# A change to a kernel

A Trainium2 kernel in raw Bass. Each change is traced through the code before it is run; then its result is given, and at the end why.

## The inputs

From the reference program:

~~~python
kernel_name = 'mk_xattn_ffn_d1_seqx_r8_3dfa0d'
~~~

The reference program's inputs, by name, type and shape:

~~~text
x: float32 [8, 128, 256]
ctx_2048: float32 [8, 128, 256]
mask_SxS2_bc0: bool [128, 128]
mask_BxS2_bk0: bool [8, 128]
L0_xattn_Wq: float32 [256, 256]
L0_xattn_bq: float32 [256]
L0_xattn_Wk: float32 [64, 256]
L0_xattn_bk: float32 [64]
L0_xattn_Wv: float32 [64, 256]
L0_xattn_bv: float32 [64]
L0_xattn_Wo: float32 [256, 256]
L0_xattn_bo: float32 [256]
L0_ffn_w_gate: float32 [1024, 256]
L0_ffn_w_up: float32 [1024, 256]
L0_ffn_w_down: float32 [256, 1024]
L0_ffn_ln_weight: float32 [1024]
~~~

## The kernel

This version passes the check below. Parts that the changes do not touch are left out, as marked.

~~~python
from contextlib import ExitStack
import concourse.bass as bass
from concourse import mybir
ALU = mybir.AluOpType
ACT = mybir.ActivationFunctionType
F32 = mybir.dt.float32
BF16 = mybir.dt.bfloat16
F16 = mybir.dt.float16
U8 = mybir.dt.uint8
AX_X = mybir.AxisListType.X
P = 128
HD = 8
NJ = 4
NHH = 2
NR = 4
Q = 32
BIG = -float(2 ** 100)
MROW = 24
MSCALE = 256.0
ROUND = 12582912.0
LN_EPS, RMS_EPS, QEPS = 1e-5, 1e-6, 1e-5
QP = 127.0
OFF = 3
NBUF = 3
def xattn_ffn(nc, x, ctx_in, causal, padding, wq, bq, wk, bk, wv, bv, wo, bo, wg, wu, wd, lnw, out):
    B, S, H = x.shape
    I = wg.shape[0]
    KB = H // P
    IB = I // P
    HALF = 512
    NC = I // HALF
    NG = NHH * NJ
    PL = NHH * NR
    SC = float(HD) ** -0.5
    assert S == P and NG * NR * HD == H and PL == 8
    with ExitStack() as ctx:
        def sb(name, shape, dt):
            return ctx.enter_context(nc.sbuf_tensor(name, shape, dt))
        def sem(name):
            return ctx.enter_context(nc.semaphore(name))
        ps_max = ctx.enter_context(nc.psum_tensor("ps_max", [P, 2, HALF], F32))
        ps_exp = ctx.enter_context(nc.psum_tensor("ps_exp", [P, 2, HALF], F32))
        ps_pv = ctx.enter_context(nc.psum_tensor("ps_pv", [P, 2, HALF], F32))
        ps_a = ctx.enter_context(nc.psum_tensor("ps_a", [P, HALF], F32))
        ps_b = ctx.enter_context(nc.psum_tensor("ps_b", [P, HALF], F32))
        X = sb("X", [P, B, H], F32)
        C = sb("C", [P, B, H], F32)
# ... lines 48 to 62 left out
        id_b = sb("id_b", [P, P], BF16)
# ... lines 64 to 84 left out
        QA = sb("QA", [P, NBUF, PL, P], F16)
        KZ = sb("KZ", [P, NBUF, NHH, NJ, P], F16)
        V = sb("V", [P, B, NG, Q], F32)
# ... lines 88 to 90 left out
        PT = sb("PT", [P, 8, HALF], F32)
        OT = sb("OT", [P, NHH, HALF], F32)
# ... lines 93 to 101 left out
        amx = sb("amx", [P, B], F32)
        sx = sb("sx", [P, B], F32)
        rsx = sb("rsx", [P, B], F32)
        xy = sb("xy", [P, 2, H], F32)
        xq = sb("xq", [P, B, H], BF16)
        wsum = sb("wsum", [P, 3], F32)
        wmean = sb("wmean", [P, 3], F32)
        wscale = sb("wscale", [P, 3], F32)
        junk = sb("junk", [P, IB * H], BF16)
# ... lines 111 to 115 left out
        wdT = sb("wdT", [P, IB, H], BF16)
        sg_gate = sb("sg_gate", [P, B], F32)
        su_up = sb("su_up", [P, B], F32)
        su_sq = sb("su_sq", [P, B], F32)
        xqT = sb("xqT", [P, 2, KB, P], BF16)
        sil = sb("sil", [P, 2, HALF], F32)
        hh_, hw, hy = (raw[:, :].rearrange("p (n i) -> p n i", n=2) for raw in (wg_raw, wu_raw, wd_raw))
# ... lines 123 to 126 left out
        Y = sb("Y", [P, B, H], F32)
# ... lines 128 to 136 left out
        dve_step = sem("dve_step")
# ... lines 138 to 148 left out
        xn_ready = sem("xn_ready")
        xb_ready = sem("xb_ready")
        a_full, a_free = sem("a_full"), sem("a_free")
        b_full, b_free = sem("b_full"), sem("b_free")
        k_split, q_split = sem("k_split"), sem("q_split")
        max_full, max_read = sem("max_full"), sem("max_read")
        m_half = sem("m_half")
        m_land = [sem("m_land0"), sem("m_land1")]
        exp_full, exp_done = sem("exp_full"), sem("exp_done")
        pv_full, pv_read = sem("pv_full"), sem("pv_read")
        stats2 = sem("stats2")
        xq_ready = sem("xq_ready")
        abs_done = sem("abs_done")
        wsc_ready = sem("wsc_ready")
        w_quant = sem("w_quant")
        t_full = sem("t_full")
        t_act, t_dve = sem("t_act"), sem("t_dve")
        x_full, x_free = sem("x_full"), sem("x_free")
        g_full, sil_done, u_read = sem("g_full"), sem("sil_done"), sem("u_read")
        h_done = sem("h_done")
        ssq_done = sem("ssq_done")
        sh_ready = sem("sh_ready")
        pw_in, pw_out = sem("pw_in"), sem("pw_out")
        hy_act = sem("hy_act")
        hy_done = sem("hy_done")
# ... lines 174 to 176 left out
        SLOTS = range(-2, B + 4)
        b_use = {}
        for t in SLOTS:
            for kind, b in (("m", t - 1), ("at", t - 3), ("n0", t - 2), ("o", t - 3), ("n1", t - 2)):
                if 0 <= b < B:
                    b_use[kind, b] = len(b_use)
        A_AT = {(-2, 1): ("xc", 0), (-2, 3): ("proj", 0), (-1, 1): ("kt", 0), (-1, 3): ("qt", 0),
                (0, 0): ("xc", 1), (0, 2): ("proj", 1), (0, 4): ("kt", 1),
# ... lines 185 to 189 left out
        def a_use(kind, f):
            return a_uses[kind, f]
        WP = 1024
        NWP = 3 * IB * H // WP
        def wpart(n, quantised=False):
            k, c = divmod(n, NWP // 3)
            cols = slice(WP * c, WP * c + WP)
            if quantised:
                return (wg_q, wu_q, wd_q)[k][:, :, :].rearrange("p a b -> p (a b)")[:, cols]
            return (wg_raw, wu_raw, wd_raw)[k][:, cols]
        def w_slot(n):
            return WSLOT + (NWP - 1) * n // NWP
        WSLOT = 2
        STEPS = [(t, i) for t in SLOTS for i in range(8)]
        LAST_EXP = (B + 1, OFF + 1)
        HEAD = [s for s in STEPS if s <= LAST_EXP]
        CUTS = [(B + 1, 7), (B + 2, 4), (B + 2, 7), STEPS[-1]]
        PERIODS = range(B + 4)
        def tail(n):
            if n >= len(CUTS):
                return []
            return [s for s in STEPS if (CUTS[n - 1] if n else LAST_EXP) < s <= CUTS[n]]
        ABS_STEP = {(0, 2): 0, (0, 4): 1, (0, 7): 2}
        TR_STEP = {(B - 1, 1): 0, (B - 1, 2): 1, (B - 1, 4): 2, (B - 1, 5): 3, (B, 1): 4, (B, 2): 5}
        a_h = ps_a[:, :].bitcast(F16)
        b_h = ps_b[:, :].bitcast(F16)
        block = ctx.enter_context(nc.Block())
        @block.sync
        def _(sp):
            sp.dma_start(X[:, 0, :], x[0, :, :]).then_inc(in_x0, 16)
            sp.dma_start(C[:, 0, :], ctx_in[0, :, :]).then_inc(in_c0, 16)
            sp.dma_start(X[:, 1, :], x[1, :, :]).then_inc(in_x1, 16)
            sp.dma_start(bq_bc[:, :], bq.partition_broadcast(P)).then_inc(in_bias, 16)
            sp.dma_start(bkv_bc[:, 0:P // 2], bk.partition_broadcast(P)).then_inc(in_bias, 16)
            sp.dma_start(bkv_bc[:, P // 2:P], bv.partition_broadcast(P)).then_inc(in_bias, 16)
            sp.dma_start(C[:, 1, :], ctx_in[1, :, :]).then_inc(in_c1, 16)
            sp.dma_start(causal_u8[:, :], causal).then_inc(in_mask, 16)
# ... lines 227 to 243 left out
        def _(pool):
            g = nc.gpsimd
            steps = [0]
            def after(ins):
                steps[0] += 1
                ins.then_inc(pool_step, 1)
                pool.wait_ge(pool_step, steps[0])
            g.memset(id_f[:, :], 0.0).then_inc(pool_step, 1)
            g.memset(id_h[:, :], 0.0).then_inc(pool_step, 1)
            g.memset(id_b[:, :], 0.0).then_inc(pool_step, 1)
            steps[0] = 3
            pool.wait_ge(pool_step, 3)
            for m in (id_f, id_h, id_b):
                g.affine_select(out=m[:, :], in_=m[:, :], compare_op=ALU.not_equal, fill=1.0, base=0,
                                pattern=[[-1, P]], channel_multiplier=1).then_inc(consts, 1)
            g.memset(ones_f[:, :], 1.0).then_inc(consts, 1)
            g.memset(neg_half[:, :], -0.5).then_inc(consts, 1)
            def norm1_scale(b):
                pool.wait_ge(stats1, b + 1)
                if b == 0:
                    pool.wait_ge(consts, 5)
                after(g.tensor_scalar(var1[:, b:b + 1], mv1[:, b, 1:2], LN_EPS, None, ALU.add))
                g.tensor_tensor(rs1[:, b:b + 1], var1[:, b:b + 1], neg_half[:, 0:1], ALU.pow).then_inc(rs1_ready, 1)
            def residual_bias(f):
                if f == 0:
                    pool.wait_ge(in_bo, 16)
                g.tensor_tensor(xb[:, f, :], X[:, f, :], bo_bc[:, :], ALU.add).then_inc(xb_ready, 1)
            def split_k(f):
                pool.wait_ge(a_free, a_use("proj", f) + 1)
                if f >= 2:
                    pool.wait_ge(a_full, a_use("kt", f - 2) + 1)
                dst = k_st[:, f % 2, :, :, :].rearrange("p a j s -> p (a j) s")
                src = kf[:, f % 2, :].rearrange("p (n d) -> p n d", d=HD)
                after(g.tensor_copy(dst[:, :, 0:HD], src))
                g.tensor_copy(dst[:, :, 2 * HD:3 * HD], dst[:, :, 0:HD])
                g.tensor_tensor(dst[:, :, HD:2 * HD], src, dst[:, :, 0:HD], ALU.subtract).then_inc(k_split, 1)
            def split_q(f, h):
                if f >= 2:
                    pool.wait_ge(a_full, a_use("qt", f - 2) + 1)
                dst = q_st[:, f % 2, NR * h:NR * h + NR, :, :]
                src = qf[:, f % 2, P * h:P * h + P].rearrange("p (j r d) -> p r j d", j=NJ, r=NR)
                after(g.tensor_copy(dst[:, :, :, 0:HD], src))
                g.tensor_copy(dst[:, :, :, HD:2 * HD], dst[:, :, :, 0:HD])
                g.tensor_tensor(dst[:, :, :, 2 * HD:3 * HD], src, dst[:, :, :, 0:HD], ALU.subtract).then_inc(q_split, 1)
            def half_max(b):
                pool.wait_ge(max_read, 8 * b + 8)
                if b >= 2:
                    pool.wait_ge(b_full, b_use["m", b - 2] + 1)
                g.tensor_scalar(mh[:, b % 2, :], mx[:, b % 2, :, :].rearrange("p j n -> p (j n)"),
                                1.0 / MSCALE, None, ALU.mult).then_inc(m_half, 1)
            def norm2_scale(b):
                pool.wait_ge(stats2, b + 1)
                after(g.tensor_scalar(var2[:, b:b + 1], mv2[:, b, 1:2], LN_EPS, None, ALU.add))
                g.tensor_tensor(rs2[:, b:b + 1], var2[:, b:b + 1], neg_half[:, 0:1], ALU.pow).then_inc(rs2_ready, 1)
            def round_w(n):
                if n == 0:
                    pool.wait_ge(wsc_ready, 1)
                k = n // (NWP // 3)
                g.tensor_scalar(wpart(n), wpart(n), wscale[:, k:k + 1], ROUND, ALU.mult, ALU.add).then_inc(w_round, 1)
            def ternary_w(n):
                pool.wait_ge(w_clip, n + 1)
                g.tensor_scalar(wpart(n, True), wpart(n), 1.0, -ROUND, ALU.mult, ALU.add).then_inc(w_quant, 1)
            def step(t, i):
                f = t + 1
                if i == 0 and 0 <= t - 1 < B:
                    half_max(t - 1)
                if i == 0 and 0 <= f < B:
                    split_k(f)
                if i == (4 if t == 0 else 2) and 0 <= t and f + 2 < B:
                    norm1_scale(f + 2)
                for n in range(NWP):
                    if i == 2 and w_slot(n) == t:
                        round_w(n)
                    if i == 2 and w_slot(n) == t - 1:
                        ternary_w(n)
                if i == 3 and 0 <= f < B:
                    split_q(f, 0)
                    if f:
                        split_q(f, 1)
                if i == 3 and 0 <= t - 1 < B:
                    residual_bias(t - 1)
                if i == 3 and t == -1:
                    norm1_scale(2)
                if i == 0 and t == 2:
                    g.dma_start(lnw_bc[:, :], lnw.partition_broadcast(P)).then_inc(in_lnw, 16)
                if i == 6 and 0 <= t - 3 < B:
                    norm2_scale(t - 3)
# ... lines 331 to 344 left out
            def weigh(n):
                pool.wait_ge(u_read, NC * n + NC)
                if n == 0:
                    pool.wait_ge(in_lnw, 16)
                if n >= 2:
                    pool.wait_ge(hy_done, n - 1)
                    pool.wait_ge(hy_act, n - 1)
                cols = slice(0, HALF) if n == B - 1 else slice(0, I)
                g.tensor_tensor(hw[:, n % 2, cols], hh_[:, n % 2, cols], lnw_bc[:, cols], ALU.mult).then_inc(hw_done, 1)
            def power(n):
                pool.wait_ge(pw_in, n + 1)
                after(g.tensor_tensor(sm[:, n, 1:2], sm[:, n, 0:1], neg_half[:, 0:1], ALU.pow))
                g.tensor_tensor(sm[:, n, 2:3], su_up[:, n:n + 1], sm[:, n, 1:2], ALU.mult).then_inc(pw_out, 1)
            def round_h(n):
                pool.wait_ge(sh_ready, n + 1)
                if n >= 2:
                    pool.wait_ge(ht_full, n - 1)
                g.tensor_scalar(hy[:, n % 2, HALF:I], hw[:, n % 2, HALF:I], sm[:, n, 4:5], ROUND, ALU.mult, ALU.add).then_inc(hy_done, 1)
            for n in PERIODS:
                for t, i in tail(n):
# ... lines 365 to 372 left out
        def _(act):
            a = nc.scalar
            act.dma_start(wq_raw[:, :, :], wq.rearrange("(o p) h -> p o h", p=P)).then_inc(in_wq, 16)
            act.dma_start(wkv_raw[0:P // 2, :], wk).then_inc(in_wkv, 16)
            act.dma_start(wkv_raw[P // 2:P, :], wv).then_inc(in_wkv, 16)
            act.wait_ge(w_tr, 1)
            a.activation(wqT[:, :, :].rearrange("p a b -> p (a b)"), ps_max[:, 0, :], ACT.Copy).then_inc(w_ev, 1)
            def evac_wkv():
                act.wait_ge(w_tr, 2)
                a.activation(wkvT[:, :, :].rearrange("p a b -> p (a b)"), ps_max[:, 1, 0:KB * P], ACT.Copy).then_inc(w_ev, 1)
            def evac_xc(f):
                act.wait_ge(a_full, a_use("xc", f) + 1)
                a.activation(xcT[:, :, :].rearrange("p a b -> p (a b)"), ps_a[:, :], ACT.Copy).then_inc(a_free, 1)
            def evac_q(f):
                act.wait_ge(a_full, a_use("qt", f) + 1)
                if f >= NBUF:
                    act.wait_ge(exp_full, 8 * (f - NBUF) + 8)
                a.activation(QA[:, f % NBUF, :, :].rearrange("p a b -> p (a b)"), a_h, ACT.Copy).then_inc(a_free, 1)
            def exp_bank(e):
                act.wait_ge(exp_full, e + 1)
                if e >= 8:
                    act.wait_ge(pv_full, (e - 8) // 4 + 1)
                a.activation(PT[:, e % 8, :], ps_exp[:, e % 2, :], ACT.Exp, scale=SC).then_inc(exp_done, 1)
            def evac_o(u):
                act.wait_ge(pv_full, u + 1)
                if u >= 2:
                    act.wait_ge(b_full, b_use[("n0", "n1")[u % 2], u // 2 - 1] + 1)
                a.activation(OT[:, u % 2, :], ps_pv[:, u % 2, :], ACT.Copy).then_inc(pv_read, 1)
            def evac_at(b):
                act.wait_ge(b_full, b_use["at", b] + 1)
                a.activation(atT[:, :, :].rearrange("p a b -> p (a b)"), ps_b[:, 0:KB * P], ACT.Copy).then_inc(b_free, 1)
            def evac_m(b):
                act.wait_ge(b_full, b_use["m", b] + 1)
                if b == WSLOT - 1:
                    act.wait_ge(wsc_ready, 1)
                if b >= 2:
                    act.wait_ge(m_land[b % 2], 16 * (b // 2))
                a.activation(mT[:, b % 2, :], b_h[0:NJ * PL, 0:P], ACT.Copy).then_inc(b_free, 1)
            def abs_sum(k):
                act.wait_ge(in_ffn[k], 16)
                if k:
                    act.wait_ge(abs_done, k)
                a.activation(junk[:, :], (wg_raw, wu_raw, wd_raw)[k][:, :], ACT.Abs,
                             accum_out=wsum[:, k:k + 1]).then_inc(abs_done, 1)
            def evac_wT(n):
                act.wait_ge(t_full, 2 * n + 1)
                dst = (wgT[:, 0, :], wuT[:, 0, :], wdT[:, 0:IB // 2, :].rearrange("p a b -> p (a b)"))[n]
                a.activation(dst, ps_a[:, :].bitcast(BF16), ACT.Copy).then_inc(t_act, 1)
            def step(t, i):
                kind, f = A_AT.get((t, i), (None, None))
                if kind == "xc":
                    evac_xc(f)
                    if f == 0:
                        evac_wkv()
                e = 8 * (t - 1) + i - OFF
                if 0 <= e < 8 * B:
                    exp_bank(e)
                if i == 0 and 0 <= t - 1 < B:
                    evac_m(t - 1)
                u = (e - 2) // 4
                if (e - 2) % 4 == 3 and 0 <= u < 2 * B:
                    evac_o(u)
                if kind == "qt":
                    evac_q(f)
                if i == 2 and 0 <= t - 3 < B:
                    evac_at(t - 3)
                if TR_STEP.get((t, i), 1) % 2 == 0:
                    evac_wT(TR_STEP[t, i] // 2)
                if t == -1 and i == 5:
                    act.wait_ge(w_tr, 3)
                    a.activation(woT[:, :, :].rearrange("p a b -> p (a b)"), ps_exp[:, 0, :], ACT.Copy).then_inc(w_ev, 1)
                if (t, i) in ABS_STEP:
                    abs_sum(ABS_STEP[t, i])
            for t, i in HEAD:
                step(t, i)
            def silu(n, c):
                k = NC * n + c
                act.wait_ge(g_full, k + 1)
                if k >= 2:
                    act.wait_ge(u_read, k - 1)
                a.activation(sil[:, k % 2, :], ps_max[:, k % 2, :], ACT.Silu, scale=sg_gate[:, n:n + 1]).then_inc(sil_done, 1)
            def square(n):
                act.wait_ge(u_read, NC * n + NC)
                act.wait_ge(abs_done, 3 + n)
                a.activation(junk[:, 0:I], hh_[:, n % 2, :], ACT.Square, accum_out=ssq[:, n:n + 1]).then_inc(abs_done, 1)
            def round_h(n):
                act.wait_ge(sh_ready, n + 1)
                if n >= 2:
                    act.wait_ge(ht_full, n - 1)
                a.activation(hy[:, n % 2, 0:HALF], hw[:, n % 2, 0:HALF], ACT.Copy, scale=sm[:, n, 4:5], bias=ROUND).then_inc(hy_act, 1)
            def evac_h(n):
                act.wait_ge(ht_full, n + 1)
                a.activation(hqT[:, n % 2, :, :].rearrange("p a b -> p (a b)"),
                             ps_pv[:, :, :].rearrange("p a b -> p (a b)"), ACT.Copy, bias=-ROUND).then_inc(ht_free, 1)
# ... lines 467 to 479 left out
        def _(dve):
            v = nc.vector
            steps = [0]
            def after(ins):
                steps[0] += 1
                ins.then_inc(dve_step, 1)
                dve.wait_ge(dve_step, steps[0])
            def stats_x(b):
                after(v.bn_stats(bn1[:, b, :], X[:, b, :]))
                v.bn_aggr(mv1[:, b, :], bn1[:, b, :]).then_inc(stats1, 1)
            def norm1(f):
                dve.wait_ge(rs1_ready, f + 1)
                if f >= 2:
                    dve.wait_ge(a_full, a_use("xc", f - 2) + 1)
                v.tensor_scalar(xn[:, f % 2, :], X[:, f, :], mv1[:, f, 0:1], rs1[:, f:f + 1],
                                ALU.subtract, ALU.mult).then_inc(xn_ready, 1)
            dve.wait_ge(in_x0, 16)
            stats_x(0)
# ... lines 498 to 507 left out
            def query_mask():
                dve.wait_ge(in_mask, 48)
                after(v.tensor_scalar(causal_b[:, :], causal_u8[:, :], BIG, None, ALU.mult))
                v.tensor_scalar(pad_b[:, :], pad_u8[:, :], BIG, None, ALU.mult).then_inc(cmask, 1)
                v.scalar_tensor_tensor(mask_q[:, :, :], padrow_u8[:, :, :], BIG,
                                       causal_b[:, :].unsqueeze(1).to_broadcast([P, B, P]), ALU.mult, ALU.add).then_inc(mask_ready, 1)
            def first_split_q():
                dve.wait_ge(bufs, 4)
                dst = q_st[:, 0, NR:2 * NR, :, :]
                src = qf[:, 0, P:2 * P].rearrange("p (j r d) -> p r j d", j=NJ, r=NR)
                dve.wait_ge(a_free, a_use("proj", 0) + 1)
                after(v.tensor_copy(dst[:, :, :, 0:HD], src))
                v.tensor_copy(dst[:, :, :, HD:2 * HD], dst[:, :, :, 0:HD])
                v.tensor_tensor(dst[:, :, :, 2 * HD:3 * HD], src, dst[:, :, :, 0:HD], ALU.subtract).then_inc(q_split, 1)
            def key_mask():
                dve.wait_ge(w_tr, 4)
                after(v.tensor_copy(mask_t[:, :], ps_exp[:, 1, :].bitcast(BF16)[:, 0:P + B]))
                v.tensor_tensor(mask_k[:, :, :], mask_t[:, 0:P].unsqueeze(1).to_broadcast([P, B, P]),
                                mask_t[:, P:P + B].unsqueeze(2).to_broadcast([P, B, P]), ALU.add).then_inc(mask_ready, 1)
            def max_bank(n):
                b, pl = n // 8, n % 8
                dve.wait_ge(max_full, n + 1)
                if pl == 0 and b >= 2:
                    dve.wait_ge(m_half, b - 1)
                v.reduce_max(mx[:, b % 2, :, pl], ps_max[:, n % 2, :].rearrange("p (j k) -> p j k", j=NJ), AX_X).then_inc(max_read, 1)
            def weight_scales():
                dve.wait_ge(b_full, b_use["m", WSLOT - 1] + 1)
                after(v.tensor_scalar(wmean[:, :], ps_b[:, 256:259], 1.0 / (I * H), QEPS, ALU.mult, ALU.max))
                v.reciprocal(wscale[:, :], wmean[:, :]).then_inc(wsc_ready, 1)
            def normalise(b, h):
                dve.wait_ge(b_full, b_use[("n0", "n1")[h], b] + 1)
                src = ps_b[:, :].rearrange("p (r j c) -> p r j c", r=NR, j=NJ)
                after(v.reciprocal(rden[:, h, :, :], src[:, :, :, HD]))
                v.tensor_tensor(at[:, b % 2, P * h:P * h + P].rearrange("p (j r d) -> p r j d", j=NJ, r=NR),
                                src[:, :, :, 0:HD],
                                rden[:, h, :, :].unsqueeze(3).to_broadcast([P, NR, NJ, HD]), ALU.mult).then_inc(b_free, 1)
            def evac_proj(f):
                dve.wait_ge(a_full, a_use("proj", f) + 1)
                if f >= 2:
                    dve.wait_ge(q_split, 2 * (f - 1))
                    dve.wait_ge(k_split, f - 1)
                v.tensor_tensor(kf[:, f % 2, :], ps_a[:, H:H + P // 2], bkv_bc[:, 0:P // 2], ALU.add)
                v.tensor_tensor(V[:, f, :, 0:HD], ps_a[:, H + P // 2:H + P].rearrange("p (n d) -> p n d", d=HD),
                                bkv_bc[:, P // 2:P].rearrange("p (n d) -> p n d", d=HD), ALU.add)
                v.tensor_tensor(qf[:, f % 2, :], ps_a[:, 0:H], bq_bc[:, :], ALU.add).then_inc(a_free, 1)
            def evac_k(f):
                dve.wait_ge(a_full, a_use("kt", f) + 1)
                if f >= NBUF:
                    dve.wait_ge(exp_full, 8 * (f - NBUF) + 8)
                for j in range(NJ):
                    rows = slice(Q * j, Q * j + Q)
                    last = v.tensor_copy(KZ[rows, f % NBUF, :, j, :],
                                         a_h[rows, 0:NHH * P].rearrange("p (a k) -> p a k", a=NHH))
                last.then_inc(a_free, 1)
            def residual(b):
                dve.wait_ge(b_full, b_use["o", b] + 1)
                dve.wait_ge(xb_ready, b + 1)
                v.tensor_tensor(X1[:, b, :], ps_b[:, 0:H], xb[:, b, :], ALU.add).then_inc(b_free, 1)
                dve.wait_ge(b_free, b_use["o", b] + 1)
                after(v.bn_stats(bn2[:, b, :], X1[:, b, :]))
                v.bn_aggr(mv2[:, b, :], bn2[:, b, :]).then_inc(stats2, 1)
            def quant_x(b):
                dve.wait_ge(rs2_ready, b + 1)
                y = xn2[:, b % 2, :]
                after(v.tensor_scalar(y, X1[:, b, :], mv2[:, b, 0:1], rs2[:, b:b + 1], ALU.subtract, ALU.mult))
                after(v.tensor_reduce(amx[:, b:b + 1], y, AX_X, ALU.max, apply_absolute_value=True))
                after(v.tensor_scalar(sx[:, b:b + 1], amx[:, b:b + 1], QEPS, 1.0 / QP, ALU.max, ALU.mult))
                after(v.reciprocal(rsx[:, b:b + 1], sx[:, b:b + 1]))
                after(v.tensor_scalar(xy[:, b % 2, :], y, rsx[:, b:b + 1], ROUND, ALU.mult, ALU.add))
                v.tensor_scalar(xq[:, b, :], xy[:, b % 2, :], ROUND, None, ALU.subtract).then_inc(xq_ready, 1)
            def clip_w(n):
                dve.wait_ge(w_round, n + 1)
                v.tensor_scalar(wpart(n), wpart(n), ROUND - 1.0, ROUND + 1.0, ALU.max, ALU.min).then_inc(w_clip, 1)
            def evac_wT(n):
                dve.wait_ge(t_full, 2 * n + 2)
                dst = (wgT[:, 1, :], wuT[:, 1, :], wdT[:, IB // 2:IB, :].rearrange("p a b -> p (a b)"))[n]
                v.tensor_copy(dst, ps_a[:, :].bitcast(BF16)).then_inc(t_dve, 1)
            def step(t, i):
                f = t + 1
                n = 8 * t + i
                if 0 <= n < 8 * B:
                    max_bank(n)
                if i == 6:
                    for m in range(NWP):
                        if w_slot(m) == t:
                            clip_w(m)
                if i == 0 and t == WSLOT:
                    weight_scales()
                if i == 3 and 0 <= t - 2 < B:
                    normalise(t - 2, 0)
                kind, b = A_AT.get((t, i), (None, None))
                if kind == "proj":
                    evac_proj(b)
                if i == 4 and t == -2:
                    first_split_q()
                    norm1(1)
                if i == 2 and t == -1:
                    query_mask()
                if i == 5 and 0 <= t - 3 < B:
                    residual(t - 3)
                if kind == "kt":
                    evac_k(b)
                if i == 7 and 0 <= t - 2 < B:
                    normalise(t - 2, 1)
                if i == 1 and 0 <= t - 4 < B:
                    quant_x(t - 4)
                if i == 5 and t == -1:
                    key_mask()
                if i == 1 and -1 <= t and f + 2 < B:
                    if t == -1:
                        dve.wait_ge(in_x, 16)
                    stats_x(f + 2)
                if i == 6 and -1 <= t and f + 2 < B:
                    norm1(f + 2)
                if TR_STEP.get((t, i), 0) % 2 == 1:
                    evac_wT(TR_STEP[t, i] // 2)
            for t, i in HEAD:
                step(t, i)
            def scales(b0, b1):
                after(v.tensor_scalar(sg_gate[:, b0:b1], sx[:, b0:b1], wmean[:, 0:1], None, ALU.mult))
                after(v.tensor_scalar(su_up[:, b0:b1], sx[:, b0:b1], wmean[:, 1:2], None, ALU.mult))
                after(v.scalar_tensor_tensor(su_sq[:, b0:b1], su_up[:, b0:b1], 1.0 / I, su_up[:, b0:b1], ALU.mult, ALU.mult))
            def evac_xq(n):
                dve.wait_ge(x_full, n + 1)
                v.tensor_copy(xqT[:, n % 2, :, :].rearrange("p a b -> p (a b)"),
                              ps_a[:, :].bitcast(BF16)[:, 0:KB * P]).then_inc(x_free, 1)
            def gate_up(n, c):
                k = NC * n + c
                dve.wait_ge(sil_done, k + 1)
                if c == 0 and n >= 2:
                    dve.wait_ge(abs_done, 3 + n - 1)
                    dve.wait_ge(hw_done, n - 1)
                v.tensor_tensor(hh_[:, n % 2, HALF * c:HALF * c + HALF], ps_exp[:, k % 2, :], sil[:, k % 2, :],
                                ALU.mult).then_inc(u_read, 1)
            def h_max(n):
                if n == B - 1:
                    after(v.tensor_tensor(hw[:, n % 2, HALF:I], hh_[:, n % 2, HALF:I], lnw_bc[:, HALF:I], ALU.mult))
                dve.wait_ge(hw_done, n + 1)
                v.tensor_reduce(hmx[:, n:n + 1], hw[:, n % 2, :], AX_X, ALU.max, apply_absolute_value=True).then_inc(h_done, 1)
            def mean_square(n):
                dve.wait_ge(abs_done, 3 + n + 1)
                v.tensor_scalar(sm[:, n, 0:1], ssq[:, n:n + 1], su_sq[:, n:n + 1], RMS_EPS, ALU.mult, ALU.add).then_inc(pw_in, 1)
            def scale_h(n):
                s = lambda k: sm[:, n, k:k + 1]
                dve.wait_ge(pw_out, n + 1)
                dve.wait_ge(h_done, n + 1)
                after(v.tensor_scalar(s(5), hmx[:, n:n + 1], s(2), QEPS, ALU.mult, ALU.max))
                after(v.reciprocal(s(3), s(5)))
                v.tensor_scalar(s(4), s(3), s(2), QP, ALU.mult, ALU.mult).then_inc(sh_ready, 1)
                after(v.tensor_scalar(s(6), s(5), wmean[:, 2:3], 1.0 / QP, ALU.mult, ALU.mult))
            def result(n):
                dve.wait_ge(o_full, n + 1)
                v.scalar_tensor_tensor(Y[:, n, :], ps_b[:, 0:H], sm[:, n, 6:7], X1[:, n, :], ALU.mult, ALU.add).then_inc(o_free, 1)
            scales(0, B - 2)
            for n in PERIODS:
                for t, i in tail(n):
                    step(t, i)
                if n == len(CUTS):
                    scales(B - 2, B)
                if n == 0:
                    evac_xq(0)
                if n + 1 < B:
                    evac_xq(n + 1)
                if 0 <= n - 1 < B:
                    mean_square(n - 1)
                if n < B:
                    gate_up(n, 0)
                    gate_up(n, 1)
                if 0 <= n - 1 < B:
                    h_max(n - 1)
                    scale_h(n - 1)
                if 0 <= n - 4:
                    result(n - 4)
        @block.tensor
        def _(pe):
            T = nc.tensor
# ... lines 684 to 686 left out
            for o in range(KB):
                for k in range(KB):
                    last = T.transpose(ps_max[:, 0, H * k + P * o:H * k + P * o + P], wq_raw[:, o, P * k:P * k + P], id_f[:, :])
            last.then_inc(w_tr, 1)
            def wkv_T():
                pe.wait_ge(in_wkv, 32)
                for k in range(KB):
                    last = T.transpose(ps_max[:, 1, P * k:P * k + P], wkv_raw[:, P * k:P * k + P], id_f[:, :])
                last.then_inc(w_tr, 1)
            def xc_T(f):
                if f:
                    pe.wait_ge(a_free, a_use("xc", f))
                pe.wait_ge(xn_ready, f + 1)
                if f <= 2:
                    pe.wait_ge((in_c0, in_c1, in_c)[f], 16)
                for k in range(KB):
                    T.transpose(ps_a[:, P * k:P * k + P], xn[:, f % 2, P * k:P * k + P], id_f[:, :])
                for k in range(KB):
                    last = T.transpose(ps_a[:, P * (KB + k):P * (KB + k) + P], C[:, f, P * k:P * k + P], id_f[:, :])
                last.then_inc(a_full, 1)
            def project(f):
                pe.wait_ge(a_free, a_use("proj", f))
                if f == 0:
                    pe.wait_ge(w_ev, 2)
                for k in range(KB):
                    mm(ps_a[:, 0:H], xcT[:, k, :], wqT[:, k, :], start=(k == 0), stop=(k == KB - 1))
                for k in range(KB):
                    last = mm(ps_a[:, H:H + P], xcT[:, KB + k, :], wkvT[:, k, :], start=(k == 0), stop=(k == KB - 1))
                last.then_inc(a_full, 1)
            def k_T(f):
                pe.wait_ge(a_free, a_use("kt", f))
                pe.wait_ge(k_split, f + 1)
                for h in range(NHH):
                    last = T.transpose(a_h[:, P * h:P * h + P], k_st[:, f % 2, h, :, :].rearrange("p j s -> p (j s)"), id_h[:, :])
                last.then_inc(a_full, 1)
            def q_T(f):
                pe.wait_ge(a_free, a_use("qt", f))
                pe.wait_ge(q_split, 2 * f + 2)
                for n in range(PL):
                    last = T.transpose(a_h[:, P * n:P * n + P], q_st[:, f % 2, n, :, :].rearrange("p j s -> p (j s)"), id_h[:, :])
                last.then_inc(a_full, 1)
            def b_ready(kind, b):
                if b_use[kind, b]:
                    pe.wait_ge(b_free, b_use[kind, b])
            def m_T(b):
                b_ready("m", b)
                pe.wait_ge(m_half, b + 1)
                last = T.transpose(b_h[0:NJ * PL, 0:P], mh[:, b % 2, :], id_h[:, :])
                if b == WSLOT - 1:
                    pe.wait_ge(abs_done, 3)
                    last = mm(ps_b[:, 256:259], ones_f[:, :], wsum[:, :], start=True, stop=True)
                last.then_inc(b_full, 1)
            def o_T(b, h):
                b_ready(("n0", "n1")[h], b)
                pe.wait_ge(pv_read, 2 * b + h + 1)
                for r in range(NR):
                    last = T.transpose(ps_b[:, P * r:P * r + P], OT[:, h, P * r:P * r + P], id_f[:, :])
                last.then_inc(b_full, 1)
            def at_T(b):
                b_ready("at", b)
                for k in range(KB):
                    last = T.transpose(ps_b[:, P * k:P * k + P], at[:, b % 2, P * k:P * k + P], id_f[:, :])
                last.then_inc(b_full, 1)
            def o_proj(b):
                b_ready("o", b)
                for k in range(KB):
                    last = mm(ps_b[:, 0:H], atT[:, k, :], woT[:, k, :], start=(k == 0), stop=(k == KB - 1))
                last.then_inc(b_full, 1)
            def max_scores(n):
                b, pl = n // 8, n % 8
                bf = b % NBUF
                if pl == 0:
                    pe.wait_ge(a_free, a_use("qt", b) + 1)
                if n >= 2:
                    pe.wait_ge(max_read, n - 1)
                dst = ps_max[:, n % 2, :]
                mm(dst, id_b[:, :], mask_q[:, b, :].unsqueeze(1).to_broadcast([P, NJ, P]), start=True, stop=False)
                mm(dst, QA[:, bf, pl, :], KZ[:, bf, pl // NR, :, :].rearrange("p j k -> p (j k)"),
                   start=False, stop=True).then_inc(max_full, 1)
            def exp_scores(e):
                b, gi = e // 8, e % 8
                bf = b % NBUF
                h, j = gi // NJ, gi % NJ
                if gi == 0:
                    pe.wait_ge(m_land[b % 2], 16 * (b // 2 + 1))
                if e >= 2:
                    pe.wait_ge(exp_done, e - 1)
                dst = ps_exp[:, e % 2, :]
                mm(dst, id_b[:, :], mask_k[:, b, :].unsqueeze(1).to_broadcast([P, NR, P]), start=True, stop=False)
                mm(dst, KZ[:, bf, h, j, :], QA[:, bf, NR * h:NR * h + NR, :].rearrange("p r k -> p (r k)"),
                   start=False, stop=True).then_inc(exp_full, 1)
            def pv(u):
                b, h = u // 2, u % 2
                pe.wait_ge(exp_done, 4 * u + 4)
                if u >= 2:
                    pe.wait_ge(pv_read, u - 1)
                for j in range(NJ):
                    last = mm(ps_pv[Q * j:Q * j + Q, h, :], V[:, b, NJ * h + j, :], PT[:, (4 * u + j) % 8, :],
                              start=True, stop=True)
                last.then_inc(pv_full, 1)
            def ternary_T(m):
                n, k = divmod(m, 2)
                if m == 0:
                    pe.wait_ge(a_free, len(a_uses))
                elif k == 1:
                    pe.wait_ge(t_act, n + 1)
                else:
                    pe.wait_ge(t_dve, n)
                pe.wait_ge(w_quant, NWP // 3 * (n + 1))
                dst = ps_a[:, :].bitcast(BF16)
                if n < 2:
                    for o in range(IB):
                        last = T.transpose(dst[:, P * o:P * o + P], (wg_q, wu_q)[n][:, o, P * k:P * k + P], id_b[:, :])
                else:
                    for i in range(IB // 2):
                        for o in range(KB):
                            col = P * (IB // 2 * k + i)
                            last = T.transpose(dst[:, H * i + P * o:H * i + P * o + P], wd_q[:, o, col:col + P], id_b[:, :])
                last.then_inc(t_full, 1)
            def step(t, i):
                f = t + 1
                n, e = 8 * t + i, 8 * (t - 1) + i - OFF
                if n == 0:
                    pe.wait_ge(mask_ready, 1)
                    pe.wait_ge(w_ev, 2)
                if e == 0:
                    pe.wait_ge(mask_ready, 2)
                    pe.wait_ge(w_ev, 3)
                if 0 <= n < 8 * B:
                    max_scores(n)
                kind, f = A_AT.get((t, i), (None, None))
                if kind == "xc":
                    xc_T(f)
                    if f == 0:
                        wkv_T()
                if kind == "proj":
                    project(f)
                if 0 <= e < 8 * B:
                    exp_scores(e)
                if i == 0 and 0 <= t - 1 < B:
                    m_T(t - 1)
                if i == 2 and 0 <= t - 3 < B:
                    at_T(t - 3)
                if i == 3 and 0 <= t - 2 < B:
                    o_T(t - 2, 0)
                if i == 5 and 0 <= t - 3 < B:
                    o_proj(t - 3)
                if kind == "kt":
                    k_T(f)
                if i == 7 and 0 <= t - 2 < B:
                    o_T(t - 2, 1)
                if kind == "qt":
                    q_T(f)
                if (e - 1) % 4 == 3 and 0 <= e - 1 < 8 * B:
                    pv((e - 1) // 4)
                if t == -1 and i == 5:
                    pe.wait_ge(in_wo, 16)
                    for o in range(KB):
                        for k in range(KB):
                            last = T.transpose(ps_exp[:, 0, H * k + P * o:H * k + P * o + P],
                                               wo_raw[:, o, P * k:P * k + P], id_f[:, :])
                    last.then_inc(w_tr, 1)
                    pe.wait_ge(cmask, 1)
                    tb = ps_exp[:, 1, :].bitcast(BF16)
                    T.transpose(tb[:, 0:P], causal_b[:, :], id_b[:, :])
                    T.transpose(tb[:, P:P + B], pad_b[:, :], id_b[0:B, 0:B]).then_inc(w_tr, 1)
                if (t, i) in TR_STEP:
                    ternary_T(TR_STEP[t, i])
            for t, i in HEAD:
                step(t, i)
            def xq_T(n):
                pe.wait_ge(xq_ready, n + 1)
                if n == 0:
                    pe.wait_ge(t_dve, 3)
                if n:
                    pe.wait_ge(x_free, n)
                for k in range(KB):
                    last = T.transpose(ps_a[:, :].bitcast(BF16)[:, P * k:P * k + P], xq[:, n, P * k:P * k + P], id_b[:, :])
                last.then_inc(x_full, 1)
            def gate_up(n, c):
                k = NC * n + c
                if c == 0:
                    pe.wait_ge(x_free, n + 1)
                if k >= 2:
                    pe.wait_ge(u_read, k - 1)
                if n == 0:
                    pe.wait_ge(t_act, 3)
                    pe.wait_ge(t_dve, 3)
                    pe.wait_ge(max_read, 8 * B)
                    pe.wait_ge(exp_done, 8 * B)
                cols = slice(HALF * c, HALF * c + HALF)
                for kb in range(KB):
                    mm(ps_max[:, k % 2, :], xqT[:, n % 2, kb, :], wgT[:, kb, cols], start=(kb == 0), stop=(kb == KB - 1))
                for kb in range(KB):
                    last = mm(ps_exp[:, k % 2, :], xqT[:, n % 2, kb, :], wuT[:, kb, cols], start=(kb == 0), stop=(kb == KB - 1))
                last.then_inc(g_full, 1)
            def h_T(n):
                pe.wait_ge(hy_done, n + 1)
                pe.wait_ge(hy_act, n + 1)
                if n:
                    pe.wait_ge(ht_free, n)
                for i in range(IB):
                    col = P * (i % (IB // 2))
                    last = T.transpose(ps_pv[:, i // (IB // 2), col:col + P], hy[:, n % 2, P * i:P * i + P], id_f[:, :])
                last.then_inc(ht_full, 1)
            def down(n):
                pe.wait_ge(ht_free, n + 1)
                if n:
                    pe.wait_ge(o_free, n)
                else:
                    pe.wait_ge(b_free, len(b_use))
                for i in range(IB):
                    last = mm(ps_b[:, 0:H], hqT[:, n % 2, i, :], wdT[:, i, :], start=(i == 0), stop=(i == IB - 1))
                last.then_inc(o_full, 1)
            for n in PERIODS:
                for t, i in tail(n):
                    step(t, i)
                if n == 0:
                    xq_T(0)
                if n + 1 < B:
                    xq_T(n + 1)
                if n < B:
                    gate_up(n, 0)
                    gate_up(n, 1)
                if 0 <= n - 3 < B:
                    h_T(n - 3)
                if 0 <= n - 4:
                    down(n - 4)
_INS = ["x", "ctx_2048", "mask_SxS2_bc0", "mask_BxS2_bk0", "L0_xattn_Wq", "L0_xattn_bq", "L0_xattn_Wk", "L0_xattn_bk",
        "L0_xattn_Wv", "L0_xattn_bv", "L0_xattn_Wo", "L0_xattn_bo", "L0_ffn_w_gate", "L0_ffn_w_up", "L0_ffn_w_down",
        "L0_ffn_ln_weight"]
def kernel(**inputs):
# ... lines 919 to 924 left out
    for name in _INS:
        a = _np.ascontiguousarray(inputs[name])
        arrays[f"in_{name}"] = a
        args.append(nc.dram_tensor(f"in_{name}", a.shape, _mybir.dt.from_np(a.dtype), kind="ExternalInput").ap())
    o = nc.dram_tensor("out_0", inputs["x"].shape, _mybir.dt.float32, kind="ExternalOutput").ap()
    xattn_ffn(nc, *args, o)
    r = _run(nc, [arrays], core_ids=[0])
    return r.results[0]["out_0"]
~~~

## The check

Each version is built for the chip and then run in the instruction-level simulator with its race detector on. The run must end, and the outputs must be finite and agree with the reference within bounds. A version can fail by a data race, a semaphore race, a deadlock, NaN or inf, wrong values, a read of memory that it has not written, or a refusal by the build. The simulator fills memory that was never written with NaN and refuses most reads of bytes that still belong to an earlier tile. The race detector takes semaphore waits and drains, with what follows from them, as order. Queue order serves between TensorE's matmuls and transposes, except in the row-tile case below; on another engine it does not order a compute instruction's write after an earlier compute instruction's read, whatever the distance. It also counts as data races, when nothing orders them, two engines on one PSUM bank and 32-partition quadrant, reads included; two matmuls from different row tiles of one tiling mode into one bank and quadrant; and two Pool instructions in which different Q7 cores both read or both write the same 16 partitions, the cores being counted from each operand's start partition. A wait on an engine's compute instruction covers its earlier compute instructions. Most reads of SBUF or PSUM bytes last written under another tensor's name are refused, padding included.

## Change 1, to the kernel above

~~~diff
--- before.py
+++ after.py
@@ -203,7 +203,8 @@
         STEPS = [(t, i) for t in SLOTS for i in range(8)]
         LAST_EXP = (B + 1, OFF + 1)
         HEAD = [s for s in STEPS if s <= LAST_EXP]
-        CUTS = [(B + 1, 7), (B + 2, 4), (B + 2, 7), STEPS[-1]]
+        CUTS = [LAST_EXP, (B + 1, 7), (B + 2, 4), (B + 2, 7), STEPS[-1]]
+        XQ_STEP = {(B, 5): 0, (B, 6): 1}
         PERIODS = range(B + 4)
         def tail(n):
             if n >= len(CUTS):
@@ -578,6 +579,10 @@
             def clip_w(n):
                 dve.wait_ge(w_round, n + 1)
                 v.tensor_scalar(wpart(n), wpart(n), ROUND - 1.0, ROUND + 1.0, ALU.max, ALU.min).then_inc(w_clip, 1)
+            def evac_xq(n):
+                dve.wait_ge(x_full, n + 1)
+                v.tensor_copy(xqT[:, n % 2, :, :].rearrange("p a b -> p (a b)"),
+                              ps_a[:, :].bitcast(BF16)[:, 0:KB * P]).then_inc(x_free, 1)
             def evac_wT(n):
                 dve.wait_ge(t_full, 2 * n + 2)
                 dst = (wgT[:, 1, :], wuT[:, 1, :], wdT[:, IB // 2:IB, :].rearrange("p a b -> p (a b)"))[n]
@@ -621,16 +626,14 @@
                     norm1(f + 2)
                 if TR_STEP.get((t, i), 0) % 2 == 1:
                     evac_wT(TR_STEP[t, i] // 2)
+                if (t, i) in XQ_STEP:
+                    evac_xq(XQ_STEP[t, i])
             for t, i in HEAD:
                 step(t, i)
             def scales(b0, b1):
                 after(v.tensor_scalar(sg_gate[:, b0:b1], sx[:, b0:b1], wmean[:, 0:1], None, ALU.mult))
                 after(v.tensor_scalar(su_up[:, b0:b1], sx[:, b0:b1], wmean[:, 1:2], None, ALU.mult))
                 after(v.scalar_tensor_tensor(su_sq[:, b0:b1], su_up[:, b0:b1], 1.0 / I, su_up[:, b0:b1], ALU.mult, ALU.mult))
-            def evac_xq(n):
-                dve.wait_ge(x_full, n + 1)
-                v.tensor_copy(xqT[:, n % 2, :, :].rearrange("p a b -> p (a b)"),
-                              ps_a[:, :].bitcast(BF16)[:, 0:KB * P]).then_inc(x_free, 1)
             def gate_up(n, c):
                 k = NC * n + c
                 dve.wait_ge(sil_done, k + 1)
@@ -662,11 +665,9 @@
             for n in PERIODS:
                 for t, i in tail(n):
                     step(t, i)
-                if n == len(CUTS):
+                if n == len(CUTS) - 1:
                     scales(B - 2, B)
-                if n == 0:
-                    evac_xq(0)
-                if n + 1 < B:
+                if 1 < n + 1 < B:
                     evac_xq(n + 1)
                 if 0 <= n - 1 < B:
                     mean_square(n - 1)
@@ -784,6 +785,15 @@
                     last = mm(ps_pv[Q * j:Q * j + Q, h, :], V[:, b, NJ * h + j, :], PT[:, (4 * u + j) % 8, :],
                               start=True, stop=True)
                 last.then_inc(pv_full, 1)
+            def xq_T(n):
+                pe.wait_ge(xq_ready, n + 1)
+                if n == 0:
+                    pe.wait_ge(t_dve, 3)
+                if n:
+                    pe.wait_ge(x_free, n)
+                for k in range(KB):
+                    last = T.transpose(ps_a[:, :].bitcast(BF16)[:, P * k:P * k + P], xq[:, n, P * k:P * k + P], id_b[:, :])
+                last.then_inc(x_full, 1)
             def ternary_T(m):
                 n, k = divmod(m, 2)
                 if m == 0:
@@ -852,17 +862,10 @@
                     T.transpose(tb[:, P:P + B], pad_b[:, :], id_b[0:B, 0:B]).then_inc(w_tr, 1)
                 if (t, i) in TR_STEP:
                     ternary_T(TR_STEP[t, i])
+                if (t, i) in XQ_STEP:
+                    xq_T(XQ_STEP[t, i])
             for t, i in HEAD:
                 step(t, i)
-            def xq_T(n):
-                pe.wait_ge(xq_ready, n + 1)
-                if n == 0:
-                    pe.wait_ge(t_dve, 3)
-                if n:
-                    pe.wait_ge(x_free, n)
-                for k in range(KB):
-                    last = T.transpose(ps_a[:, :].bitcast(BF16)[:, P * k:P * k + P], xq[:, n, P * k:P * k + P], id_b[:, :])
-                last.then_inc(x_full, 1)
             def gate_up(n, c):
                 k = NC * n + c
                 if c == 0:
@@ -901,9 +904,7 @@
             for n in PERIODS:
                 for t, i in tail(n):
                     step(t, i)
-                if n == 0:
-                    xq_T(0)
-                if n + 1 < B:
+                if 1 < n + 1 < B:
                     xq_T(n + 1)
                 if n < B:
                     gate_up(n, 0)
~~~

### Trace

1. The hunks in order.
 - `CUTS` gains `LAST_EXP` at the front, so it has five entries. `XQ_STEP = {(B, 5): 0, (B, 6): 1}` is new.
 - DVE: `evac_xq` is defined earlier, unchanged (`ps_a`, `xqT`, `x_full`, `x_free`), and `step` calls it at `XQ_STEP`.
 - DVE: the old `evac_xq` definition below `scales` is removed.
 - DVE period loop: `scales(B - 2, B)` fires at `n == len(CUTS) - 1`; `evac_xq(0)` goes, and the guard becomes `1 < n + 1 < B`.
 - PE: `xq_T` moves up unchanged, is called in `step`, and its copy below goes.
 - PE period loop: `xq_T(0)` and `xq_T(1)` are removed from it.
 - The ACT and Pool period loops are partly left out and are not in the diff.

2. Sizes. `NG * NR * HD == H` gives 8*4*8 = 256, so KB = 2. `evac_wT` fills `wgT[:, 0, :]` from 1024 bf16 columns, so I = 1024, IB = 8, NC = 2, NWP = 6. `w_slot` for n = 0..5 gives 2, 2, 3, 4, 5, 6. PE's `ternary_T(4)` at (B,1) waits `w_quant` 6, which needs `clip_w(5)` on DVE at (6,6). DVE blocks at (B,2) on `t_full` 6, so the passing code needs (6,6) before (B,2): B is at least 7.

3. `tail` with the new `CUTS`. tail(0) is `LAST_EXP < s <= LAST_EXP`, empty. tail(1) is (B+1,5) to (B+1,7), tail(2) reaches (B+2,4), tail(3) reaches (B+2,7), tail(4) reaches (B+3,7). No step is lost; each group is one period later. `scales(B - 2, B)` still runs at n = 4, now following tail(4), which holds `quant_x(B - 1)` at (B+3,1). Its readers start at period B-2 >= 5, and `evac_xq(5)` at n = 4 comes after `scales`. That ordering survives.

4. Does the early `xq_T(0)` find its data and bank? At (B,5), `pe.wait_ge(xq_ready, 1)` is met by `quant_x(0)` at (4,1), and `xq_ready` 2 by `quant_x(1)` at (5,1); both precede (B,5) for B >= 7. `ps_a` was last filled by `ternary_T(5)` at (B,2), which itself waits `t_act` 3; `pe.wait_ge(t_dve, 3)` covers its evacuation. All `a_uses` ended before `ternary_T(0)` through `a_free`. `xq_T(1)` waits `x_free` 1. The bank is ordered on both sides.

5. Does the new placement deadlock? At (B,5) PE issues `exp_scores`, `o_proj(B - 3)`, then `xq_T(0)`. DVE does `residual(B - 3)`, whose `b_full` comes from that earlier `o_proj`, then `evac_xq(0)`. At (B,6) PE waits `x_free` 1, already due from DVE's (B,5), and DVE waits `x_full` 2. No loop forms. In period 0 PE's `gate_up(0, c)` has k = 0, 1 and no `u_read` wait; its `exp_done` 8B comes from (B+1,2) and `max_read` 8B from DVE at slot B-1. `down(0)` at n = 4 waits `b_free` `len(b_use)`, and `residual(B - 1)` at (B+2,5) is in tail(3). The printed order runs on.

6. Is `xqT` reused safely? `evac_xq(2)` writes slot 0 and waits `x_full` 3, incremented by `xq_T(2)` in period 1, after `gate_up(0, 1)` on PE. A wait on that transpose covers the earlier matmuls. `evac_xq(3)` in period 2 likewise follows `gate_up(1, 1)`. The last, `xq_T(B - 1)`, is in period B-2, after `gate_up(B - 3, 1)`, the last reader of that slot's previous contents. This closes.

7. Which waits left with the moved blocks? Before the change DVE ran HEAD, then `scales(0, B - 2)`, then `evac_xq(0)`. The chain was: `scales` writes `sg_gate`; `evac_xq(0)` increments `x_free` later on DVE; PE `gate_up(0, 0)` waits `x_free` 1; `last.then_inc(g_full, 1)`; ACT `silu(0, 0)` waits `g_full` 1 and reads `scale=sg_gate[:, n:n + 1]`. Now `evac_xq(0)` and `evac_xq(1)` are both inside HEAD, at (B,5) and (B,6), while `scales(0, B - 2)` still follows HEAD, after (B+1,4). Question: does anything else place `silu(0, 0)` after `scales`?

8. The waits into `silu(0, 0)`, one by one. Its own is `g_full` 1; `if k >= 2` skips `u_read`. PE before that increment waits `x_free` 1 (DVE at (B,5)), `t_act` 3, `t_dve` 3 (DVE at (B,2)), `max_read` 8B (DVE at (B-1,7)) and `exp_done` 8B (ACT). HEAD waits on PE for `b_free`, such as `b_ready("n0", B - 1)`, also point to DVE steps inside HEAD. `scales` signals only `dve_step`, through `after`, and in the printed lines only DVE waits on it. None of these is past `scales`.

9. Does a later period repair the order? `silu(0, 1)` has k = 1, also without `u_read`, and reads the same column `sg_gate[:, 0:1]`. `silu(1, 0)` has k = 2 and waits `u_read` 1, from DVE `gate_up(0, 0)`, issued after `scales`, whose writes have completed behind `after`; so n >= 1 is ordered. DVE `gate_up(0, 0)` itself waits for `sil_done` 1, so it is downstream of the read. The unordered pair is DVE's write of `sg_gate[:, 0:B-2]` against ACT's reads of column 0 in `silu(0, 0)` and `silu(0, 1)`. The Trainium skill's overview states that engines run in parallel and synchronise only through semaphores, so program position on two engines orders nothing.

10. Would it appear first as an unwritten read? After `normalise(B - 1, 0)` at (B+1,3), DVE has three small operations to make in `scales`. PE has `pv` of the last half and four 512-column matmuls before `g_full`, and ACT has `evac_o` at (B+1,4). The write likely lands first, so the value would probably be right, yet the race is still there. ACT's period loop is left out; `silu` itself is printed in full and had no need of another wait.

11. The other readers of `scales`. `su_up` is read by Pool's `power(0)` after `pw_in` 1, from DVE `mean_square(0)` in period 1, after `scales`. `su_sq` is read on DVE, with `after` in between. Both close.

12. Weighing: bank reuse, slot reuse and progress all close. The early `evac_xq(0)` loses the `x_free` edge from `scales(0, B - 2)` to `silu(0, 0)`, and none of the waits in step 8 replaces it. The lack of order holds on every schedule, while an actually early read is only possible. The forecast is a data race on `sg_gate` between DVE and ACT.

Verdict before the run: it fails with a data race (chance of passing: 6 in 100).

### Result

The version failed with a data race.

~~~text
RaceCondition: Single-core race (core 0)
READ(sg_gate) without proper synchronization with prior op WRITE(sg_gate) which is DVE instruction #252, but this READ is only synchronized with DVE instructions through #243.
Prior Instruction I-1378 : DVE TensorScalarPtr out=[dt.float32@sg_gate_set:[[8, 128], [1, 6]]] in=[dt.float32@sx_set:[[8, 128], [1, 6]], dt.float32@wmean_set:[[3, 128], [1, 1]]] op0=AluOpType.mult reverse0=False op1=AluOpType.bypass reverse1=False apply_transpose=False is_tensor_scalar_addr=False is_scalar_tensor_tensor=False is_tensor_tensor_scan=False negate_second_output=False  update:S[dve_step]++1
Current Instruction I-775 : ACT Activation wait:S[g_full]>=1 out=[dt.float32@sil_set:[[1024, 128], [1, 512]]] in=[dt.float32@ps_max_set:[[1024, 128], [1, 512]], 0, dt.float32@sg_gate_set:[[8, 128], [1, 1]], 0] func=ActivationFunctionType.Silu  update:S[sil_done]++1
~~~

## Trying a fix

Step 7 found this fault. DVE #252 is the `sg_gate` write of `scales(0, B - 2)`; six columns make B 8. ACT I-775 is `silu(0, 0)`, waiting `g_full` 1. Its known #243 fits `normalise(6, 1)`, nine instructions earlier. A dedicated semaphore restores the edge without moving `evac_xq`.

~~~diff
--- before.py
+++ after.py
@@ -169,4 +169,5 @@
         ssq_done = sem("ssq_done")
         sh_ready = sem("sh_ready")
+        sg_ready = sem("sg_ready")
         pw_in, pw_out = sem("pw_in"), sem("pw_out")
         hy_act = sem("hy_act")
@@ -450,4 +451,6 @@
                 k = NC * n + c
                 act.wait_ge(g_full, k + 1)
+                if k == 0:
+                    act.wait_ge(sg_ready, 1)
                 if k >= 2:
                     act.wait_ge(u_read, k - 1)
@@ -632,5 +635,5 @@
                 step(t, i)
             def scales(b0, b1):
-                after(v.tensor_scalar(sg_gate[:, b0:b1], sx[:, b0:b1], wmean[:, 0:1], None, ALU.mult))
+                v.tensor_scalar(sg_gate[:, b0:b1], sx[:, b0:b1], wmean[:, 0:1], None, ALU.mult).then_inc(sg_ready, 1)
                 after(v.tensor_scalar(su_up[:, b0:b1], sx[:, b0:b1], wmean[:, 1:2], None, ALU.mult))
                 after(v.scalar_tensor_tensor(su_sq[:, b0:b1], su_up[:, b0:b1], 1.0 / I, su_up[:, b0:b1], ALU.mult, ALU.mult))
~~~

The first `sg_gate` write now signals ACT before both slice-0 reads. The second increment follows DVE's `after` waits, hence the first increment, so the wait at 1 is safe. Later slices remain ordered through `u_read`, and `su_up` still waits before `su_sq`. `scales` needs nothing from `silu`, so no cycle is added. One more semaphore is used. The left-out period loops remain the main risk, a small one. Chance of passing: 91 in 100.

The patched version passed the check.

The run confirms that the missing edge was the fault and that nothing it hid stops the check; the patched version was not run on a chip. The patch cures it: each `sg_gate` write now raises `sg_ready`, which ACT awaits once, and the early `evac_xq` stays. It costs one semaphore and gives up no part of the change. `silu(0, 1)` is covered by the same wait, and the printed code shows no other place to mend.

## Why change 1 failed

In the passing kernel DVE ran `scales(0, B - 2)` before `evac_xq(0)`, so `x_free` 1, which PE `gate_up(0, 0)` awaits before it raises `g_full`, covered the write. The deciding rule is in the code and the message; the Trainium skill's overview says engines synchronise only through semaphores. A chip has no order here either, so a stale scale is possible there; how often was not run.

The trace in hindsight. Steps 7 and 8 decided it, and both hold: no remaining wait into `silu(0, 0)` lies past `scales`.

B, bounded in step 2 as at least 7, is 8. Step 8 walked only printed waits; ACT's period loop is left out, and the message's bound of #243 settles that no unseen wait closed the gap. Step 10's view that the write likely lands first was a guess; the checker reports missing order, and no run shows the value. Step 9's `silu(0, 1)` is a second reader the message does not name; in the patched version it follows the wait for `sg_ready` in `silu(0, 0)` on the same engine, and step 9's `u_read` order serves the later periods without a further wait.

To carry over. When a block that signals a semaphore is moved earlier on its engine, list the reads and writes that used to stand before that signal on the same queue and no longer do, and check whether another engine's conflicting access to the same bytes was ordered after them only through that signal.
